# A change to a kernel

A Trainium2 kernel in raw Bass. Each change is traced through the code before it is run; then its result is given, and at the end why.

## The inputs

The reference program's inputs, by name, type and shape:

~~~text
x: float32 [8, 100, 256]
ctx_1024: float32 [8, 361, 256]
L0_attn_Win_f: float32 [1024, 256]
L0_attn_convw_f: float32 [512, 4]
L0_attn_convb_f: float32 [512]
L0_attn_Wx_f: float32 [80, 512]
L0_attn_Wdt_f: float32 [512, 16]
L0_attn_bdt_f: float32 [512]
L0_attn_Alog_f: float32 [512, 32]
L0_attn_Dp_f: float32 [512]
L0_attn_Wout_f: float32 [256, 512]
L0_attn_ln_g_f: float32 [256]
L0_attn_ln_b_f: float32 [256]
L0_attn_Win_b: float32 [1024, 256]
L0_attn_convw_b: float32 [512, 4]
L0_attn_convb_b: float32 [512]
L0_attn_Wx_b: float32 [80, 512]
L0_attn_Wdt_b: float32 [512, 16]
L0_attn_bdt_b: float32 [512]
L0_attn_Alog_b: float32 [512, 32]
L0_attn_Dp_b: float32 [512]
L0_attn_Wout_b: float32 [256, 512]
L0_attn_ln_g_b: float32 [256]
L0_attn_ln_b_b: float32 [256]
L0_attn_Wfuse: float32 [256, 512]
L0_attn_bfuse: float32 [256]
L0_xattn_Wv: float32 [256, 256]
L0_xattn_Wk: float32 [256, 256]
L0_xattn_Wq: float32 [256, 256]
L0_xattn_Wo: float32 [256, 256]
L0_xattn_bo: float32 [256]
L0_ffn_Wg: float32 [256, 8]
L0_ffn_W1: float32 [8, 256, 1024]
L0_ffn_b1: float32 [8, 1024]
L0_ffn_W2: float32 [8, 1024, 256]
L0_ffn_b2: float32 [8, 256]
L0_ffn_Ws1: float32 [256, 1024]
L0_ffn_bs1: float32 [1024]
L0_ffn_Ws2: float32 [1024, 256]
L0_ffn_bs2: float32 [256]
~~~

## The kernel

This version passes the check below. Parts that the changes do not touch are left out, as marked.

~~~python
from contextlib import ExitStack
import numpy as np
import concourse.bass as bass
from concourse import mybir
F32 = mybir.dt.float32
F32R = mybir.dt.float32r
BF16 = mybir.dt.bfloat16
I32 = mybir.dt.int32
U32 = mybir.dt.uint32
ALU = mybir.AluOpType
ACT = mybir.ActivationFunctionType
AX = mybir.AxisListType
P = 128
B, L, D = 8, 100, 256
T = B * L
KD = D // P
DI = 2 * D
CT = DI // P
N = 32
R = D // 16
TAPS = 4
S = 361
KT = -(-S // P)
SE = S + S % 2
SL = S - (KT - 1) * P
H = 16
HD = D // H
HT = H // KD
F = 1024
FT = F // P
E = 8
# ... lines 32 to 35 left out
Q = 2
BQ = B // Q
TQ = T // Q
DIRS = 2
PADS = 4
# ... lines 41 to 50 left out
SCALED_SLOTS, SB_DECAYS = 2, 2
# ... lines 52 to 55 left out
GROUPS = H // 2
# ... lines 57 to 71 left out
SHARED_LAG, HIDDEN_SLOTS, FETCHED_EARLY = 2, 4, 2
ROUTE_CONSTS = 16
KEY_BANK, HEAD_BANK = 7, 6
# ... lines 75 to 85 stand in the diff
SILU_EARLY = 2
MIX_EARLY = ((0, 0), (0, 1), (0, 2), (0, 3), (1, 0), (1, 1))
# ... lines 88 to 92 left out
V_TAP, V_CONVB, V_BDT, V_D, V_ALOG = 0, TAPS, TAPS + 1, TAPS + 2, TAPS + 3
# ... lines 94 to 109 left out
def products_of(d):
    early = [("z", c) for c in range(CT) if d == 0 and c < SILU_EARLY]
# ... lines 112 to 117 left out
def bank_jobs():
    jobs = []
# ... lines 120 to 142 left out
    turns(0, 1)
    jobs.append((("fuse", 0), "v"))
# ... lines 145 to 155 stand in the diff
    return jobs
JOBS = bank_jobs()
JOB = {key: n for n, (key, _) in enumerate(JOBS)}
# ... lines 159 to 161 left out
def decoder_layer(nc, x, ctxT, winT, wxT, wdtT, woutT, vec, ln_g, ln_b, wfuseT, bfuse,
                  wqT, wkT, wvT, woT, bo, wg, w1, b1, w2, b2, out):
    stack = ExitStack()
    with stack:
        def sb(name, shape, dt=F32, scope=stack):
            return scope.enter_context(nc.sbuf_tensor(name, shape, dt))
        def sem(name):
# ... lines 169 to 176 stand in the diff
        xn_tok = sb("xn_tok", [L, B, D])
        stats = sb("stats", [L, DIRS * B, 6])
# ... lines 179 to 201 left out
        early = ExitStack()
# ... lines 203 to 223 left out
        rows_dram = [nc.dram_tensor(f"rows{d}", [2, N, T], F32, kind="Internal").ap() for d in range(DIRS)]
        mixer.close()
        late = ExitStack()
        mix_pair = [[(dt_sb, dtu)[h // 2][d][0:L, 2 * (h % 2):2 * (h % 2) + 2, 0:D] for h in range(B // 2)]
                    for d in range(DIRS)]
# ... lines 229 to 236 stand in the diff
        wq_sb, wk_sb, wv_sb, wo_sb = (sb(n, [P, KD, D], scope=attn) for n in ("wq_sb", "wk_sb", "wv_sb", "wo_sb"))
        wk_part, wv_part = ([sb(f"{w}_{n}", [P, KD, D], F32R, scope=attn) for n in "hl"] for w in ("wk", "wv"))
        v_sb = [sb(f"v{r}", [P, KT, H // PAR, VW], scope=attn) for r in range(2)]
        probs = [sb(f"probs{r}", [L, 2, KT * P], scope=attn) for r in range(2)]
# ... lines 241 to 248 left out
        def in_place(name, shape):
            with ExitStack() as first:
                raw = sb(f"{name}_raw", shape, scope=first)
# ... lines 252 to 259 left out
        before = sb("before", [L, L], BF16, scope=moe)
# ... lines 261 to 272 left out
        xn3_part = [sb(f"xn3_{n}", [P, KD, T], F32R, scope=moe) for n in "hl"]
# ... lines 274 to 316 left out
        mixw_in = sem("mixw_in")
        bias_in = sem("bias_in")
# ... lines 319 to 324 stand in the diff
        route_consts = sem("route_consts")
        blanks_stored = sem("blanks_stored")
# ... lines 327 to 363 left out
        job_done = sem("job_done")
        copied = {"a": sem("copied_by_act"), "v": sem("copied_by_dve")}
# ... lines 366 to 399 left out
        y_summed = sem("y_summed")
        last_product = sem("last_product")
# ... lines 402 to 409 stand in the diff
        k_high = sem("k_high")
        kv_split = sem("kv_split")
        ctx_split = sem("ctx_split")
        k_done = sem("k_done")
        v_done = sem("v_done")
        k_copied = sem("k_copied")
        v_copied = sem("v_copied")
        scores_ready = sem("scores_ready")
# ... lines 418 to 437 left out
        def bank(key):
            shift = FIRST_BANK + (len(MIX_EARLY) if JOB[key] > LAST_OF_MIXER else 0)
            return ps[:, (JOB[key] + shift) % 8, :]
        def job_bank_free(eng, key):
            before = JOB[key] - 8
            if before >= 0:
                eng.wait_ge(copied[OWNER[before]], COPIED[before])
        def job_result(eng, key):
            eng.wait_ge(job_done, JOB[key] + 1)
        def job_copied(eng, key):
            eng.wait_ge(copied[OWNER[JOB[key]]], COPIED[JOB[key]])
        def chunk(q):
            return slice(q * TQ, (q + 1) * TQ)
        def pair(h):
            return slice(2 * h, 2 * h + 2)
        def tile(k):
            return slice(k * P, (k + 1) * P)
        def head_at(pos):
# ... lines 456 to 461 stand in the diff
            return probsT[g // 2 % 2][g % 2 * 2 + i]
        def turned_probs_free(eng, b, g):
            step = STEPS_OF * b + g // 2
            if step >= 2:
                eng.wait_ge(pv_done, step - 1)
# ... lines 467 to 478 left out
        def _(sp):
# ... lines 480 to 499 left out
            def load_row(to, signal, which, i):
                d, q, _, n = place(i)
                sp.dma_start(to[:], rows_dram[d][which, n:n + 1, chunk(q)].rearrange("o t -> (o t)")
                             .partition_broadcast(P)).then_inc(signal, 16)
# ... lines 504 to 511 left out
            for i in range(STEPS):
# ... lines 513 to 516 left out
                if on_pool(ahead) and ahead < STEPS:
                    if ahead // POOL_EVERY >= B_SLOTS:
# ... lines 519 to 528 stand in the diff
                             w1[at].rearrange("e (k p) f -> p (e k) f", p=P)).then_inc(signal, 16)
                sp.dma_start(to[:, B1_AT:WP], b1[at].rearrange("e p f -> p (e f)")).then_inc(signal, 16)
# ... lines 531 to 536 stand in the diff
            sp.dma_start(b1_shared[:], b1[E]).then_inc(shared_in, 16)
            sp.dma_start(shared_raw[:, W2_AT:B1_AT].rearrange("p (f d) -> p f d", f=FT),
# ... lines 539 to 554 stand in the diff
                if turn > 0:
                    sp.wait_ge(tile_silu, FT * turn)
# ... lines 557 to 575 left out
            sp.dma_start(out.rearrange("b l d -> (b l) d"), sums[FIRST_ROW:FIRST_ROW + T]).then_inc(out_stored, 16)
            sp.wait_ge(out_stored, 16)
        @block.gpsimd
        def _(pool):
            made = 0
            def fill(t, value):
                nonlocal made
                nc.gpsimd.memset(t, value).then_inc(consts, 1)
                made += 1
                pool.wait_ge(consts, made)
            def where(t, compare, value, base, pattern, step):
                nonlocal made
                nc.gpsimd.affine_select(out=t, in_=t, compare_op=compare, fill=value, base=base, pattern=pattern,
                                        channel_multiplier=step).then_inc(consts, 1)
                made += 1
# ... lines 591 to 599 stand in the diff
            fill(row_sel[:], 0.0)
            for part in range(3):
                where(row_sel[:], ALU.not_equal, 1.0, -part * N, [[-1, N]], 1)
# ... lines 603 to 607 left out
            def pool_inflow(i):
                d, q, cp, _ = place(i)
# ... lines 610 to 617 left out
            def state_times_c(i):
# ... lines 619 to 621 left out
                nc.gpsimd.tensor_tensor(st, st, c_row[i % C_SLOTS][:].unsqueeze(1).broadcast_to([P, CP, TQ]),
                                        ALU.mult).then_inc(product_ready, 1)
            pool.wait_ge(dtu_ready, DIRS * CT)
            for i in range(STEPS - 1):
                if on_pool(i + POOL_AHEAD) and i + POOL_AHEAD < STEPS:
                    pool_inflow(i + POOL_AHEAD)
# ... lines 628 to 658 stand in the diff
                ins.then_inc(route_consts, 1)
# ... lines 660 to 673 left out
            constant(nc.gpsimd.affine_select(out=up_to[:], in_=up_to[:], compare_op=ALU.is_ge, fill=0.0, base=0,
                                             pattern=[[1, E], [-1, E]], channel_multiplier=0))
            constant(nc.gpsimd.iota(level[:], [[P, LEVELS]], base=0, channel_multiplier=0,
# ... lines 677 to 697 stand in the diff
                nc.gpsimd.tensor_tensor(low[:], hidden_raw[u % HIDDEN_SLOTS][:], high[:].bitcast(F32), ALU.subtract
# ... lines 699 to 735 left out
        def _(act):
# ... lines 737 to 740 left out
            def copy_out(key, dst, src, func=ACT.Copy, **how):
                job_result(act, key)
                nc.scalar.activation(dst, src, func, **how).then_inc(copied["a"], 1)
# ... lines 744 to 888 left out
            def copy_mixed(d, k, q):
                j, key = d * KD + k, ("mixT", d, k, q)
                turn = reverse if d else seqs
                copy_out(key, seqs(xT[:, j, chunk(q)]), turn(bank(key)[:, 0:TQ]), ACT.Identity,
                         scale=lng_sb[:, j:j + 1], bias=lnb_sb[:, j:j + 1])
# ... lines 894 to 896 left out
            root(Q + MIX_NORMS, B + BQ)
# ... lines 898 to 920 stand in the diff
                    nc.scalar.activation(probs[g % 2][:, j, 0:S], ps[0:L, g % 2 * 2 + j, 0:S], ACT.Exp,
                                         bias=neg_max[:, r, h:h + 1], accum_out=mass[:, r, h:h + 1]
                                         ).then_inc(probs_ready, 1)
            def copy_probs(b, g):
                act.wait_ge(probsT_ready, GROUPS * b + (g + 1))
# ... lines 926 to 928 left out
            def attend_step(b, s):
                for g in (2 * s, 2 * s + 1):
                    if (b, g) == (B - 1, ROOT_AT):
                        root(2 * Q + MIX_NORMS + 1, 0, B - 1)
# ... lines 933 to 947 stand in the diff
            for k in range(KD):
                job_result(act, ("xn3T", k, 0))
# ... lines 950 to 956 left out
            for u in range(UNITS):
                q, ft = divmod(u, FT)
                raw = hidden_raw[u % HIDDEN_SLOTS]
# ... lines 960 to 965 left out
                nc.scalar.activation(hidden_part[u % HIDDEN_SLOTS][0][:], raw[:], ACT.Copy).then_inc(hidden_high, 1)
# ... lines 967 to 1010 left out
        def _(pe):
# ... lines 1012 to 1031 left out
            def three(to, w, x, first, last):
                for n, (i, j) in enumerate(((0, 0), (0, 1), (1, 0))):
                    mm = nc.tensor.matmul(to, w[i], x[j], start=(first and n == 0), stop=(last and n == 2))
                return mm
# ... lines 1036 to 1178 left out
            def turn_mixed(d, q):
                pe.wait_ge(xn_ready, B + (B if d == 0 else B + (q + 1) * BQ))
# ... lines 1181 to 1189 left out
            turn_mixed(0, 1)
            fuse(0)
# ... lines 1192 to 1198 stand in the diff
                    turned(("xn2T", k, q), lambda b: xn_tok[:, b, tile(k)])
            def queries(q):
                for k in range(KD):
# ... lines 1202 to 1262 stand in the diff
                        m, j, par = head_at(pos)
                        mm = nc.tensor.matmul(ps[j * QUAD:(j + 1) * QUAD, HEAD_BANK, m * L:(m + 1) * L],
                                              v_sb[r][0:size, kt, m * QUADS + j, par * HD:par * HD + QUAD],
                                              turned_probs(b, pos // 2, pos % 2)[0:size, kt * L:(kt + 1) * L],
                                              start=(par == 0 and kt == 0), stop=(par == PAR - 1 and kt == KT - 1))
# ... lines 1268 to 1280 stand in the diff
                                          stop=(m == KD - 1))
                mm.then_inc(wo_done, 1)
            def attend_step(b, s):
                for g in (2 * s, 2 * s + 1):
# ... lines 1285 to 1289 left out
                        weigh_values(before, before % 2, (s - 1) % STEPS_OF)
                    if b > 0 and g == MASS_AT:
# ... lines 1292 to 1318 stand in the diff
                for s in range(STEPS_OF):
                    attend_step(b, s)
            weigh_values(B - 1, (B - 1) % 2, STEPS_OF - 1)
            spread_mass(B - 1)
            def turn_x3(q):
                pe.wait_ge(xn_ready, (1 + DIRS + 1) * B + (q + 1) * BQ)
# ... lines 1325 to 1463 left out
        def _(dve):
# ... lines 1465 to 1483 left out
            def norm_root(at, size):
                nonlocal norms
                norms += 1
                cols = slice(at, at + size)
                dve.wait_ge(std_ready, norms)
                step(nc.vector.reciprocal(rstd[:, cols], std[:, cols]))
            def norm_apply(at, src, dst):
                nc.vector.tensor_scalar(dst, src, moments[:, at, 0:1], rstd[:, at:at + 1],
                                        ALU.subtract, ALU.mult).then_inc(xn_ready, 1)
# ... lines 1493 to 1508 left out
            def copy_out(key, dst, src):
                job_result(dve, key)
                nc.vector.tensor_copy(dst, src).then_inc(copied["v"], 1)
# ... lines 1512 to 1516 left out
            for q in range(Q):
                for k in range(KD):
                    job_copied(dve, ("xnT", k, q))
                    nc.vector.tensor_copy(seqs(xT[:, KD + k, chunk(q)]), reverse(xT[:, k, chunk(q)])
# ... lines 1521 to 1528 stand in the diff
                                                  ALU.mult)
                ins.then_inc(diag_ready, 1)
# ... lines 1531 to 1534 left out
            for d in range(DIRS):
                for c in range(CT):
# ... lines 1537 to 1540 left out
                    padded, to = u_pad[g % PADS], seqs(u_sb[d][:, c, :])
                    for k in range(TAPS - 1):
                        tap = vec_sb[d][:, c, V_TAP + k:V_TAP + k + 1]
                        ins = nc.vector.scalar_tensor_tensor(to, padded[:, :, k:k + L], tap, to, ALU.mult, ALU.add)
                        if k < TAPS - 2:
                            step(ins)
                    ins.then_inc(conv_ready, 1)
# ... lines 1548 to 1551 left out
            def step_size(d, c):
# ... lines 1553 to 1557 left out
                nc.vector.tensor_tensor(e, e, v, ALU.subtract).then_inc(soft_ready, 1)
                dve.wait_ge(soft_ready, g)
                nc.vector.tensor_tensor(l, l, e, ALU.add).then_inc(dt_ready, 1)
                dve.wait_ge(dt_ready, g)
                dve.wait_ge(u_ready, g)
                nc.vector.tensor_tensor(e, l, u_sb[d][:, c, :], ALU.mult).then_inc(dtu_ready, 1)
# ... lines 1564 to 1658 left out
            def copy_mixed(d, q):
# ... lines 1660 to 1662 left out
                nc.vector.tensor_scalar(seqs(xT[:, j, chunk(q)]), turn(bank(key)[:, 0:TQ]), lng_sb[:, j:j + 1],
                                        lnb_sb[:, j:j + 1], ALU.mult, ALU.add).then_inc(copied["v"], 1)
# ... lines 1665 to 1672 left out
            def add_fused(h):
                job_result(dve, ("fuse", h))
                x_pair = x_tok[:, pair(h), :].rearrange("l b d -> l (b d)")
                nc.vector.tensor_tensor(x_pair, x_pair, bank(("fuse", h))[0:L, :], ALU.add
                                        ).then_inc(copied["v"], 1)
            dve.wait_ge(bias_added, 1)
            for q in range(Q):
# ... lines 1680 to 1683 left out
                job_copied(dve, ("fuse", h))
# ... lines 1685 to 1710 stand in the diff
                                        AX.X, ALU.max, negate=True).then_inc(max_ready, 1)
            def copy_probs(b, g):
                dve.wait_ge(probsT_ready, GROUPS * b + (g + 1))
                turned_probs_free(dve, b, g)
                nc.vector.tensor_copy(turned_probs(b, g, 0)[:], ps[:, 4, 0:KT * L]).then_inc(probsT_copied[0], 1)
            def invert_mass(b):
                dve.wait_ge(probs_ready, 2 * GROUPS * (b + 1))
# ... lines 1718 to 1736 left out
            def add_attention(b):
# ... lines 1738 to 1740 left out
                nc.vector.tensor_tensor(x2, x2, ps[0:L, KEY_BANK, 0:D], ALU.add).then_inc(x2_ready, 1)
            def attend_step(b, s):
                nonlocal steps
                for g in (2 * s, 2 * s + 1):
# ... lines 1745 to 1764 left out
                    if (b, g) == (B - 1, ROOT_AT):
                        norm_root(0, B - 1)
                        for j in range(BQ):
# ... lines 1768 to 1788 stand in the diff
            for j in range(BQ, B - 1):
                norm_apply(j, x_tok[:, j, :], rows_src[:, j, 0:D])
            copy_heads(B - 1)
            normalise_heads(B - 1)
            for k in range(KD):
                dve.wait_ge(xn3_high, k + 1)
                nc.vector.tensor_tensor(xn3_part[1][:, k, chunk(0)], bank(("xn3T", k, 0))[:, 0:TQ],
                                        xn3_part[0][:, k, chunk(0)].bitcast(F32), ALU.subtract).then_inc(xn3_low[0], 1)
# ... lines 1797 to 1949 left out
        rows = np.concatenate([c.reshape(DI, -1) for c in columns], axis=1)
# ... lines 1951 to 1992 left out
~~~

## The check

Each version is built for the chip and then run in the instruction-level simulator with its race detector on. The run must end, and the outputs must be finite and agree with the reference within bounds. A version can fail by a data race, a semaphore race, a deadlock, NaN or inf, wrong values, a read of memory that it has not written, or a refusal by the build. The simulator fills memory that was never written with NaN and refuses most reads of bytes that still belong to an earlier tile.

## Change 1, to the kernel above

~~~diff
--- before.py
+++ after.py
@@ -75,11 +75,15 @@
 QUAD = 32
 PAR = QUAD // HD
 VW = 3 * HD
-HEAD_CONSTS = 5
-MASS_AT, PROJECT_AT, KEYS_AT, VALUES_AT = 1, 2, (3, 4), (5, 6)
+HEAD_CONSTS = 2
+MASS_AT, PROJECT_AT, VALUES_AT = 1, 2, (3, 4)
 QUADS = P // QUAD
-FIRST_KEYS, FIRST_VALUES = (0, 1), (4, 5)
-CONSTS = 10 + E
+BLOCK = P // 2
+STACKED = 3 * HD
+STACKS = H // 2
+KEYS_HIGH, KEYS_LOW, QUERIES_HIGH, QUERIES_LOW = (0, 1), 2, (0, 2), 1
+FIRST_BATCHES = 2
+CONSTS = 7 + E
 TURNS = 2
 MIXW, MOEW = 16 * 9, 16 * 2
 FIRST_BANK = 4
@@ -145,11 +149,20 @@
     turns(1, 1)
     for h in range(1, B // 2):
         jobs.append((("fuse", h), "v"))
+    for m in range(KD):
+        jobs.append((("kT", 0, m), "v"))
     for q in range(Q):
         for k in range(KD):
-            jobs.append((("xn2T", k, q), "v" if q else "a"))
+            jobs.append((("xn2T", k, q), "a"))
+        if q == 0:
+            jobs.append((("v", 0, 1), "a"))
+        else:
+            for m in range(KD):
+                jobs.append((("kT", 1, m), "v"))
         for m in range(KD):
             jobs.append((("qT", m, q), "v"))
+        for b, part in (((0, 0),), ((1, 1), (1, 0)))[q]:
+            jobs.append((("v", b, part), "v" if b else "a"))
     for q in range(Q):
         for k in range(KD):
             jobs.append((("xn3T", k, q), "v" if q else "a"))
@@ -169,8 +182,6 @@
             return stack.enter_context(nc.semaphore(name))
         ps = stack.enter_context(nc.psum_tensor("ps", [P, 8, BANK], F32))
         ident = sb("ident", [P, P])
-        head_mask = sb("head_mask", [P, HT])
-        par_mask = sb("par_mask", [P, PAR])
         one = sb("one", [P, 1])
         prefer = sb("prefer", [L, E])
         x_tok = sb("x_tok", [L, B, D])
@@ -229,8 +240,12 @@
         mix_tok = [[mix_pair[d][b // 2][:, b % 2, :] for b in range(B)] for d in range(DIRS)]
         attn = ExitStack()
         xn2T = sb("xn2T", [P, KD, T], scope=attn)
-        q_part = [[sb(f"q_{n}{i}", [P, KD, T], F32R, scope=attn) for n in "hl"] for i in range(PAR)]
-        kT_part = [[sb(f"kT_{n}{r}", [P, KD, SE], F32R, scope=attn) for n in "hl"] for r in range(2)]
+        q_part = [sb(f"q_{n}", [P, KD, T], F32R, scope=attn) for n in "hl"]
+        kT_part = [sb(f"kT_{n}", [P, KD, SE], F32R, scope=attn) for n in "hl"]
+        q_stack = sb("q_stack", [P, STACKS, T], F32R, scope=attn)
+        k_stack = [sb(f"k_stack{r}", [P, STACKS, SE], F32R, scope=attn) for r in range(2)]
+        q_rows = nc.dram_tensor("q_rows", [H, STACKED, T], F32, kind="Internal").ap()
+        k_rows = [nc.dram_tensor(f"k_rows{r}", [H, STACKED, SE], F32, kind="Internal").ap() for r in range(2)]
         probsT = [[sb(f"probsT{r}{j}", [P, KT * L], scope=attn) for j in range(QUADS)] for r in range(2)]
         ctx_sb = [sb(f"ctx{r}", [P, KD, S], scope=attn) for r in range(2)]
         ctx_part = [[sb(f"ctx_{n}{r}", [P, KD, SE], F32R, scope=attn) for n in "hl"] for r in range(2)]
@@ -319,6 +334,7 @@
         xT_reversed = sem("xT_reversed")
         gate_ready = sem("gate_ready")
         attnw_in = sem("attnw_in")
+        wo_in = sem("wo_in")
         ctx_in = [sem(f"ctx_in{r}") for r in range(2)]
         moew_in = sem("moew_in")
         shared_in = sem("shared_in")
@@ -402,8 +418,10 @@
         mix_done = sem("mix_done")
         mix_copied = sem("mix_copied")
         y_gated = sem("y_gated")
-        probs_zeroed = sem("probs_zeroed")
-        mask_ready = sem("mask_ready")
+        q_stored = [sem(f"q_stored{q}") for q in range(Q)]
+        k_stored = [[sem(f"k_stored_{n}{r}") for r in range(2)] for n in ("high", "low")]
+        q_stacked = [sem(f"q_stacked{q}") for q in range(Q)]
+        k_stacked = [sem(f"k_stacked{r}") for r in range(2)]
         v_zeroed = sem("v_zeroed")
         inv_rows_ready = sem("inv_rows_ready")
         q_high = sem("q_high")
@@ -456,6 +474,38 @@
             m, rest = divmod(pos, HT)
             par, j = divmod(rest, P // QUAD)
             return m, j, par
+        def block_rows(i):
+            return slice(i * BLOCK, i * BLOCK + STACKED)
+        def keys_at(b, g):
+            if g == GROUPS - 1 and b + 2 < B:
+                return b + 2, 0
+            if g == 0 and 1 <= b < B - 1:
+                return b + 1, 1
+            return None
+        def values_at(b, g):
+            return (b + 1, VALUES_AT.index(g)) if g in VALUES_AT and 1 <= b < B - 1 else None
+        def keys_done(eng, b, m):
+            if b < FIRST_BATCHES:
+                job_result(eng, ("kT", b, m))
+            else:
+                eng.wait_ge(k_done, KD * (b - FIRST_BATCHES) + m + 1)
+        def keys_copied(eng, b, m):
+            if b < FIRST_BATCHES:
+                job_copied(eng, ("kT", b, m))
+            else:
+                eng.wait_ge(k_copied, KD * (b - FIRST_BATCHES) + m + 1)
+        def values_done(eng, b):
+            if b < FIRST_BATCHES:
+                job_result(eng, ("v", b, 0))
+            else:
+                eng.wait_ge(v_done, 2 * (b - FIRST_BATCHES) + 2)
+        def values_copied(eng, b):
+            if b < FIRST_BATCHES:
+                job_copied(eng, ("v", b, 0))
+            else:
+                eng.wait_ge(v_copied, 2 * (b - FIRST_BATCHES) + 2)
+        def key_tile(kt):
+            return slice(kt * P, min((kt + 1) * P, S))
         def group(b, g):
             return (b, b % 2, g) if g < GROUPS else (b + 1, (b + 1) % 2, g - GROUPS)
         def turned_probs(b, g, i):
@@ -519,10 +569,15 @@
                         sp.wait_ge(pool_inflow_ready, ahead // POOL_EVERY - B_SLOTS + 1)
                     load_b_row(ahead)
             job_result(sp, ("mix", DIRS - 1, B // 2 - 1))
-            for w_dram, w_sbuf in ((wqT, wq_sb), (wkT, wk_sb), (wvT, wv_sb), (woT, wo_sb)):
+            for w_dram, w_sbuf in ((wkT, wk_sb), (wvT, wv_sb), (wqT, wq_sb)):
                 sp.dma_start(w_sbuf[:], w_dram.rearrange("(k p) e -> p k e", p=P)).then_inc(attnw_in, 16)
             for b in range(2):
                 sp.dma_start(ctx_sb[b][:], ctxT[b].rearrange("(k p) s -> p k s", p=P)).then_inc(ctx_in[b], 16)
+            by_head = woT.rearrange("(m a j e) d -> a j e m d", a=PAR, j=QUADS, e=HD)
+            for j in range(QUADS):
+                for par in range(PAR):
+                    at = (j * PAR + par) * HD
+                    sp.dma_start(wo_sb[at:at + HD], by_head[par, j]).then_inc(wo_in, 16)
             def load_first(to, e, signal):
                 at = bass.ds(e, 1)
                 sp.dma_start(to[:, W1_AT:W2_AT].rearrange("p (k f) -> p k f", k=KD),
@@ -531,6 +586,35 @@
             def load_second(to, e, signal):
                 sp.dma_start(to[:, W2_AT:B1_AT].rearrange("p (f d) -> p f d", f=FT),
                              w2[bass.ds(e, 1)].rearrange("e (f p) d -> p (e f) d", p=P)).then_inc(signal, 16)
+            def store_part(rows, parts, at, signal):
+                for m in range(KD):
+                    heads = rows[m * HT:(m + 1) * HT, at * HD:(at + 1) * HD, :]
+                    sp.dma_start(heads, parts[:, m, :].bitcast(F32)).then_inc(signal, 16)
+            def store_keys(b):
+                r = b % 2
+                if b >= 2:
+                    sp.wait_ge(k_stacked[r], 16 * 2 * (b // 2))
+                sp.wait_ge(k_high, KD * (b + 1))
+                for at in KEYS_HIGH:
+                    store_part(k_rows[r], kT_part[0], at, k_stored[0][r])
+                keys_copied(sp, b, KD - 1)
+                store_part(k_rows[r], kT_part[1], KEYS_LOW, k_stored[1][r])
+            def store_queries(q):
+                rows, high, low = (t[:, :, chunk(q)] for t in (q_rows, *q_part))
+                sp.wait_ge(q_high, KD * (q + 1))
+                for at in QUERIES_HIGH:
+                    store_part(rows, high, at, q_stored[q])
+                job_copied(sp, ("qT", KD - 1, q))
+                store_part(rows, low, QUERIES_LOW, q_stored[q])
+            def load_context(b):
+                sp.wait_ge(ctx_split, 2 * (b - 1))
+                sp.dma_start(ctx_sb[b % 2][:], ctxT[b].rearrange("(k p) s -> p k s", p=P)).then_inc(ctx_in[b % 2], 16)
+            load_context(2)
+            store_keys(0)
+            store_queries(0)
+            store_keys(1)
+            load_context(3)
+            store_queries(1)
             job_copied(sp, ("fuse", B // 2 - 1))
             sp.dma_start(shared_raw[:, W1_AT:W2_AT].rearrange("p (k f) -> p k f", k=KD),
                          w1[E].rearrange("(k p) f -> p k f", p=P)).then_inc(shared_in, 16)
@@ -539,16 +623,15 @@
                          w2[E].rearrange("(f p) d -> p f d", p=P)).then_inc(shared_in, 16)
             sp.dma_start(wg_sb[:], wg.rearrange("(k p) e -> p k e", p=P)).then_inc(moew_in, 16)
             sp.dma_start(b2_sb[:], b2).then_inc(moew_in, 16)
+            for b in range(FIRST_BATCHES, B):
+                store_keys(b)
+                if b + 2 < B:
+                    load_context(b + 2)
             sp.wait_ge(route_consts, ROUTE_CONSTS)
             for rows in (slice(0, FIRST_ROW), slice(FIRST_ROW + T, ROWS)):
                 blanks = blank_rows[0:rows.stop - rows.start]
                 sp.dma_start(token_rows[rows], blanks).then_inc(blanks_stored, 16)
                 sp.dma_start(sums[rows], blanks[:, 0:D]).then_inc(blanks_stored, 16)
-            with sp.Fori(1, B // 2) as i:
-                for r in range(2):
-                    sp.wait_ge(ctx_split, 4 * i + (2 * r - 2))
-                    sp.dma_start(ctx_sb[r][:], ctxT[bass.ds(2 * i + r, 1)].rearrange("b (k p) s -> p (b k) s", p=P)
-                                 ).then_inc(ctx_in[r], 16)
             def load_weights(k):
                 r, turn = k % W_SLOTS, k - W_SLOTS + 1
                 e = sp.value_load(expert_of[0:1, k:k + 1], min_val=0, max_val=E - 1)
@@ -591,9 +674,6 @@
                 pool.wait_ge(consts, made)
             fill(ident[:], 0.0)
             where(ident[:], ALU.not_equal, 1.0, 0, [[-1, P]], 1)
-            fill(head_mask[:], HD ** -0.5)
-            where(head_mask[:], ALU.is_ge, 0.0, 0, [[-HD, HT]], 1)
-            where(head_mask[:], ALU.is_ge, 0.0, HD - 1, [[HD, HT]], -1)
             fill(one[:], 1.0)
             for e in range(E):
                 fill(prefer[:, e:e + 1], float(E - e))
@@ -628,31 +708,55 @@
                 state_times_c(i)
             def split_into(part, raw, done, count):
                 high, low = part
-                ones_of = one[:].unsqueeze(2) if len(raw.shape) == 3 else one[:]
+                ones_of = one[:]
+                for _ in raw.shape[2:]:
+                    ones_of = ones_of.unsqueeze(2)
                 nc.gpsimd.tensor_tensor(high, raw, ones_of.broadcast_to(raw.shape), ALU.mult).then_inc(done, 1)
                 pool.wait_ge(done, count + 1)
                 nc.gpsimd.tensor_tensor(low, raw, high.bitcast(F32), ALU.subtract).then_inc(done, 1)
-            def split_context(b, r, loads):
-                pool.wait_ge(ctx_in[r], 16 * loads)
-                if not isinstance(b, int) or b >= 2:
-                    pool.wait_ge(v_done, 2 * b - 2)
+            def split_context(b):
+                r = b % 2
+                pool.wait_ge(ctx_in[r], 16 * (b // 2 + 1))
+                if b >= 2:
+                    values_done(pool, b - 2)
                 split_into([part[:, :, 0:S] for part in ctx_part[r]], ctx_sb[r][:], ctx_split, 2 * b)
+            def load_stack(to, rows, signal):
+                for i in range(2):
+                    nc.gpsimd.dma_start(to[block_rows(i)], rows[i::2].rearrange("t r s -> r t s")).then_inc(signal, 16)
+            def stack_keys(b):
+                r = b % 2
+                if b >= 2:
+                    pool.wait_ge(scores_ready, GROUPS * (b - 1))
+                pool.wait_ge(k_stored[0][r], 16 * 4 * (b // 2 + 1))
+                pool.wait_ge(k_stored[1][r], 16 * 2 * (b // 2 + 1))
+                load_stack(k_stack[r], k_rows[r], k_stacked[r])
+            def stack_queries(q):
+                pool.wait_ge(q_stored[q], 16 * 6)
+                load_stack(q_stack[:, :, chunk(q)], q_rows[:, :, chunk(q)], q_stacked[q])
             job_result(pool, ("mix", DIRS - 1, B // 2 - 1))
             for r in range(2):
                 nc.gpsimd.memset(v_sb[r][:], 0.0).then_inc(v_zeroed, 1)
-            pool.wait_ge(attnw_in, 16 * 4)
-            for n, (part, raw) in enumerate(((wk_part, wk_sb), (wv_part, wv_sb))):
-                split_into([t[:] for t in part], raw[:], kv_split, 2 * n)
+            pool.wait_ge(attnw_in, 16 * 3)
+            split_into([t[:] for t in wk_part], wk_sb[:], kv_split, 0)
+            heads_of = dict(a=PAR, j=QUADS, e=HD)
+            raw = wv_sb[:].rearrange("p k d -> p (k d)").rearrange("p (x a j e) -> p a x j e", **heads_of)
+            parts = [t[:].rearrange("p k d -> p (k d)").rearrange("p (x j a e) -> p a x j e", **heads_of)
+                     for t in wv_part]
+            for par in range(PAR):
+                split_into([t[:, par] for t in parts], raw[:, par], kv_split, 2 * (par + 1))
             for r in range(2):
                 for part in ctx_part[r]:
                     nc.gpsimd.memset(part[:, :, S:].bitcast(F32), 0.0).then_inc(kv_split, 1)
             for b in range(2):
-                split_context(b, b, 1)
-            for r in range(2):
-                nc.gpsimd.memset(probs[r][:, :, S:], 0.0).then_inc(probs_zeroed, 1)
+                split_context(b)
+            stack_keys(0)
+            stack_queries(0)
             pool.wait_ge(xn_ready, (1 + DIRS + 1) * B)
             nc.gpsimd.tensor_tensor(x_tok[:], x_tok[:], bias_tok[:, 1:2, :].broadcast_to([L, B, D]), ALU.add
                                     ).then_inc(bias_added, 1)
+            stack_keys(1)
+            split_context(2)
+            stack_queries(1)
             set_up = 0
             def constant(ins):
                 nonlocal set_up
@@ -677,21 +781,19 @@
                                     allow_small_or_imprecise_dtypes=True))
             constant(nc.gpsimd.iota(tile_no[:], [[1, TILES]], base=0, channel_multiplier=0,
                                     allow_small_or_imprecise_dtypes=True))
+            split_context(3)
             pool.wait_ge(shared_in, W1_LOADED + 16)
             shared_out = shared_raw[:, W2_AT:B1_AT]
             constant(nc.gpsimd.memset(share[:], SHARED))
             constant(nc.gpsimd.tensor_tensor(shared_out, shared_out, share[:].broadcast_to([P, FT * D]), ALU.mult))
             assert set_up == ROUTE_CONSTS
+            stack_keys(2)
             for n, cols in enumerate((slice(W1_AT, W2_AT), slice(W2_AT, B1_AT))):
                 split_into([part[:, cols] for part in shared_part], shared_raw[:, cols], shared_split, 2 * n)
-            split_context(2, 0, 2)
-            def prepare(b, r, next_loads):
-                split_context(b + 1, 1 - r, next_loads)
-            job_copied(pool, ("qT", KD - 1, Q - 1))
-            with pool.Fori(1, B // 2 - 1) as i:
-                prepare(2 * i, 0, i + 1)
-                prepare(2 * i + 1, 1, i + 2)
-            prepare(B - 2, 0, B // 2)
+            for b in range(3, B):
+                stack_keys(b)
+                if b + 1 < B:
+                    split_context(b + 1)
             def low_hidden(u):
                 high, low = hidden_part[u % HIDDEN_SLOTS]
                 pool.wait_ge(hidden_high, u + 1)
@@ -898,23 +1000,42 @@
             copy_mixed(1, 0, 1)
             def high_queries(m, q):
                 job_result(act, ("qT", m, q))
-                for i in range(PAR):
-                    ins = nc.scalar.activation(q_part[i][0][:, m, chunk(q)], bank(("qT", m, q))[:, 0:TQ],
-                                               ACT.Identity, scale=par_mask[:, i:i + 1])
-                ins.then_inc(q_high, 1)
-            act.wait_ge(mask_ready, 1)
+                nc.scalar.activation(q_part[0][:, m, chunk(q)], bank(("qT", m, q))[:, 0:TQ], ACT.Copy,
+                                     scale=HD ** -0.5).then_inc(q_high, 1)
+            def high_keys(b, m):
+                keys_done(act, b, m)
+                if b:
+                    act.wait_ge(k_stored[0][(b - 1) % 2], 16 * 4 * ((b + 1) // 2))
+                src = bank(("kT", b, m))[:, 0:SE] if b < FIRST_BATCHES else ps[:, KEY_BANK, 0:SE]
+                nc.scalar.activation(kT_part[0][:, m, :], src, ACT.Copy).then_inc(k_high, 1)
+            def first_values(part):
+                size, tiles = ((P, (0, 1)), (SL, (2,)))[part]
+                job_result(act, ("v", 0, part))
+                for n, kt in enumerate(tiles):
+                    to = v_sb[0][0:size, kt].rearrange("p h (c e) -> p h c e", e=HD)[:, :, 0:VW // HD:2, :]
+                    ins = nc.scalar.activation(to, bank(("v", 0, part))[0:size, n * D:(n + 1) * D].rearrange(
+                        "p (h c e) -> p h c e", c=PAR, e=HD), ACT.Copy)
+                ins.then_inc(copied["a"], 1)
             root(Q + MIX_NORMS + 1, 0)
+            for m in range(KD):
+                high_keys(0, m)
             for k in range(KD):
                 copy_out(("xn2T", k, 0), xn2T[:, k, chunk(0)], bank(("xn2T", k, 0))[:, 0:TQ])
             root(Q + MIX_NORMS + 2, BQ)
+            act.wait_ge(v_zeroed, 2)
+            first_values(1)
             for m in range(KD):
                 high_queries(m, 0)
-            def high_keys(b, r, m, at=KEY_BANK):
-                act.wait_ge(k_done, 2 * b + (m + 1))
-                nc.scalar.activation(kT_part[r][0][:, m, :], ps[:, at, 0:SE], ACT.Copy).then_inc(k_high, 1)
+            first_values(0)
+            for k in range(KD):
+                copy_out(("xn2T", k, 1), xn2T[:, k, chunk(1)], bank(("xn2T", k, 1))[:, 0:TQ])
+            for m in range(KD):
+                high_keys(1, m)
+            for m in range(KD):
+                high_queries(m, 1)
             def exponentials(b, r, g):
                 act.wait_ge(max_ready, GROUPS * b + (g + 1))
-                if not isinstance(b, int) or GROUPS * b + g >= 2:
+                if GROUPS * b + g >= 2:
                     act.wait_ge(probsT_ready, GROUPS * b + (g - 1))
                 for j in range(2):
                     h = 2 * g + j
@@ -933,15 +1054,10 @@
                     copy_probs(b, g)
                     if group(b, g + 2)[0] < B:
                         exponentials(*group(b, g + 2))
-                    if g in KEYS_AT and b + 1 < B:
-                        high_keys(b + 1, (b + 1) % 2, KEYS_AT.index(g))
-            for m in range(KD):
-                high_keys(0, 0, m, FIRST_KEYS[m])
-            act.wait_ge(probs_zeroed, 2)
+                    if keys_at(b, g):
+                        high_keys(*keys_at(b, g))
             exponentials(0, 0, 0)
             exponentials(0, 0, 1)
-            for m in range(KD):
-                high_queries(m, 1)
             for b in range(B):
                 for s in range(STEPS_OF):
                     attend_step(b, s)
@@ -1192,7 +1308,7 @@
             turn_mixed(1, 1)
             for h in range(1, B // 2):
                 fuse(h)
-            pe.wait_ge(attnw_in, 16 * 4)
+            pe.wait_ge(attnw_in, 16 * 3)
             def turn_x2(q):
                 pe.wait_ge(xn_ready, (1 + DIRS) * B + (q + 1) * BQ)
                 for k in range(KD):
@@ -1202,61 +1318,73 @@
                     job_copied(pe, ("xn2T", k, q))
                 for m in range(KD):
                     product(("qT", m, q), P, TQ, [(wq_sb[:, k, tile(m)], xn2T[:, k, chunk(q)]) for k in range(KD)])
-            def keys(b, r, m, at=KEY_BANK):
+            def keys(b, m):
                 if m == 0:
                     pe.wait_ge(ctx_split, 2 * b + 2)
-                    if not isinstance(b, int) or b > 1:
+                if b < FIRST_BATCHES:
+                    key = ("kT", b, m)
+                    job_bank_free(pe, key)
+                    to, done = bank(key)[:, 0:SE], job_done
+                else:
+                    to, done = ps[:, KEY_BANK, 0:SE], k_done
+                    if m == 0:
+                        values_copied(pe, b - 1)
+                    else:
+                        keys_copied(pe, b, m - 1)
+                for k in range(KD):
+                    mm = three(to, [part[:, k, tile(m)] for part in wk_part],
+                               [part[:, k, :] for part in ctx_part[b % 2]], k == 0, k == KD - 1)
+                mm.then_inc(done, 1)
+            def values(b, part):
+                if b < FIRST_BATCHES:
+                    key = ("v", b, part)
+                    job_bank_free(pe, key)
+                    to, done = bank(key), job_done
+                else:
+                    to, done = ps[:, KEY_BANK, :], v_done
+                    if part == 0:
                         pe.wait_ge(x2_ready, b - 1)
-                elif at == KEY_BANK:
-                    pe.wait_ge(k_copied, 2 * b + m)
-                for k in range(KD):
-                    mm = three(ps[:, at, 0:SE], [part[:, k, tile(m)] for part in wk_part],
-                               [part[:, k, :] for part in ctx_part[r]], k == 0, k == KD - 1)
-                mm.then_inc(k_done, 1)
-            def values(b, r, part, at=KEY_BANK):
-                if at == KEY_BANK:
-                    if part == 0:
-                        pe.wait_ge(k_copied, 2 * b + KD)
                     else:
-                        pe.wait_ge(v_copied, 2 * b + part)
+                        pe.wait_ge(v_copied, 2 * (b - FIRST_BATCHES) + part)
                 for kt in ((0, 1), (2,))[part]:
                     size = P if kt < KT - 1 else SL
                     for k in range(KD):
-                        mm = three(ps[0:size, at, kt % 2 * D:(kt % 2 + 1) * D],
-                                   [part[:, k, kt * P:kt * P + size] for part in ctx_part[r]],
+                        mm = three(to[0:size, kt % 2 * D:(kt % 2 + 1) * D],
+                                   [part[:, k, kt * P:kt * P + size] for part in ctx_part[b % 2]],
                                    [part[:, k, :] for part in wv_part], k == 0, k == KD - 1)
-                mm.then_inc(v_done, 1)
+                mm.then_inc(done, 1)
             def scores(b, r, g):
-                m = 2 * g // HT
-                if g % (GROUPS // KD) == 0:
-                    pe.wait_ge(k_copied, 2 * b + (m + 1))
-                if not isinstance(b, int) or GROUPS * b + g >= 2:
+                if g == 0:
+                    pe.wait_ge(k_stacked[r], 16 * 2 * (b // 2 + 1))
+                    if b % BQ == 0:
+                        pe.wait_ge(q_stacked[b // BQ], 16 * 2)
+                if GROUPS * b + g >= 2:
                     pe.wait_ge(probs_ready, 2 * GROUPS * b + (2 * g - 2))
-                for n, (hi, lo) in enumerate(((0, 0), (0, 1), (1, 0))):
-                    for i in range(2):
-                        _, j, par = head_at(2 * g + i)
-                        rows = slice(j * QUAD, (j + 1) * QUAD)
-                        mm = nc.tensor.matmul(ps[0:L, g % 2 * 2 + i, 0:SE],
-                                              q_part[par][hi][rows, m, b * L:(b + 1) * L],
-                                              kT_part[r][lo][rows, m, :], start=(n == 0), stop=(n == 2))
+                for i in range(2):
+                    mm = nc.tensor.matmul(ps[0:L, g % 2 * 2 + i, 0:SE],
+                                          q_stack[block_rows(i), g, b * L:(b + 1) * L],
+                                          k_stack[r][block_rows(i), g, :], start=True, stop=True)
                 mm.then_inc(scores_ready, 1)
             def turn_probs(b, g):
                 pe.wait_ge(probs_ready, 2 * GROUPS * b + (2 * g + 2))
-                if not isinstance(b, int) or GROUPS * b + g >= 1:
+                if GROUPS * b + g >= 1:
                     for by in probsT_copied:
                         pe.wait_ge(by, GROUPS * b + g)
                 for j in range(2):
                     for kt in range(KT):
-                        mm = nc.tensor.transpose(ps[:, 4 + j, kt * L:(kt + 1) * L], probs[g % 2][:, j, tile(kt)],
-                                                 ident[0:L, 0:L])
+                        cols = key_tile(kt)
+                        mm = nc.tensor.transpose(ps[0:cols.stop - cols.start, 4 + j, kt * L:(kt + 1) * L],
+                                                 probs[g % 2][:, j, cols], ident[0:L, 0:L])
                 mm.then_inc(probsT_ready, 1)
             def weigh_values(b, r, s):
                 for by in probsT_copied:
                     pe.wait_ge(by, GROUPS * b + 2 * s + 2)
                 if s == 0:
-                    pe.wait_ge(v_copied, 2 * b + 2)
+                    values_copied(pe, b)
                     if b > 0:
                         pe.wait_ge(heads_ready, b)
+                    else:
+                        values_copied(pe, 1)
                 for kt in range(KT):
                     size = P if kt < KT - 1 else SL
                     for pos in range(QUADS * s, QUADS * (s + 1)):
@@ -1268,13 +1396,14 @@
                 mm.then_inc(pv_done, 1)
             def spread_mass(b):
                 pe.wait_ge(inv_rows_ready, KD * (b + 1))
-                if b + 1 < B:
-                    pe.wait_ge(v_copied, 2 * b + 4)
+                if b + 2 < B:
+                    keys_copied(pe, b + 2, KD - 1)
                 for m in range(KD):
                     mm = nc.tensor.matmul(ps[:, KEY_BANK, m * L:(m + 1) * L],
                                           inv_rows[:, tile(m)], ident[0:L, 0:L], start=True, stop=True)
                 mm.then_inc(mass_spread, 1)
             def project_heads(b):
+                pe.wait_ge(wo_in, 16 * H // KD)
                 pe.wait_ge(headsT_copied, b + 1)
                 for m in range(KD):
                     mm = nc.tensor.matmul(ps[0:L, KEY_BANK, 0:D], headsT[:, m, :], wo_sb[:, m, :], start=(m == 0),
@@ -1292,27 +1421,28 @@
                         spread_mass(b - 1)
                     if b > 0 and g == PROJECT_AT:
                         project_heads(b - 1)
-                    if b + 1 < B and g in KEYS_AT:
-                        keys(b + 1, (b + 1) % 2, KEYS_AT.index(g))
-                    if b + 1 < B and g in VALUES_AT:
-                        values(b + 1, (b + 1) % 2, VALUES_AT.index(g))
+                    if keys_at(b, g):
+                        keys(*keys_at(b, g))
+                    if values_at(b, g):
+                        values(*values_at(b, g))
+            pe.wait_ge(kv_split, 6 + 4)
+            for m in range(KD):
+                keys(0, m)
             turn_x2(0)
+            values(0, 1)
             queries(0)
-            pe.wait_ge(kv_split, 4 + 4)
-            for m in range(KD):
-                keys(0, 0, m, FIRST_KEYS[m])
+            values(0, 0)
             turn_x2(1)
             for m in range(KD):
-                job_copied(pe, ("qT", m, 0))
-            pe.wait_ge(k_copied, KD)
-            scores(0, 0, 0)
-            scores(0, 0, 1)
+                keys(1, m)
+            queries(1)
             for k in range(KD):
                 job_copied(pe, ("xn2T", k, 1))
-            for part in range(2):
-                values(0, 0, part, FIRST_VALUES[part])
-            queries(1)
-            pe.wait_ge(v_copied, 2)
+            scores(0, 0, 0)
+            keys_copied(pe, 1, KD - 1)
+            scores(0, 0, 1)
+            for part in (1, 0):
+                values(1, part)
             for m in range(KD):
                 job_copied(pe, ("qT", m, 1))
             for b in range(B):
@@ -1521,8 +1651,6 @@
                                           ).then_inc(xT_reversed, 1)
             dve.wait_ge(vec_in, 16 * DIRS)
             dve.wait_ge(consts, HEAD_CONSTS)
-            nc.vector.tensor_reduce(par_mask[:], head_mask[:].rearrange("p (j r) -> p r j", r=PAR), AX.X, ALU.add
-                                    ).then_inc(mask_ready, 1)
             for d in range(DIRS):
                 for c in range(CT):
                     ins = nc.vector.tensor_scalar(diag_d[d][:, c, :], ident[:], vec_sb[d][:, c, V_D:V_D + 1], None,
@@ -1685,26 +1813,30 @@
                 norm_x(q)
             def low_queries(m, q):
                 dve.wait_ge(q_high, q * KD + m + 1)
-                for i in range(PAR):
-                    ins = nc.vector.scalar_tensor_tensor(
-                        q_part[i][1][:, m, chunk(q)], bank(("qT", m, q))[:, 0:TQ], par_mask[:, i:i + 1],
-                        q_part[i][0][:, m, chunk(q)].bitcast(F32), ALU.mult, ALU.subtract)
-                ins.then_inc(copied["v"], 1)
-            dve.wait_ge(mask_ready, 1)
-            for m in range(KD):
-                low_queries(m, 0)
-            def low_keys(b, r, m, at=KEY_BANK):
-                dve.wait_ge(k_high, 2 * b + (m + 1))
-                nc.vector.tensor_tensor(kT_part[r][1][:, m, :], ps[:, at, 0:SE],
-                                        kT_part[r][0][:, m, :].bitcast(F32), ALU.subtract).then_inc(k_copied, 1)
-            def copy_values(b, r, part, at=KEY_BANK):
-                dve.wait_ge(v_done, 2 * b + (part + 1))
+                nc.vector.scalar_tensor_tensor(
+                    q_part[1][:, m, chunk(q)], bank(("qT", m, q))[:, 0:TQ], HD ** -0.5,
+                    q_part[0][:, m, chunk(q)].bitcast(F32), ALU.mult, ALU.subtract).then_inc(copied["v"], 1)
+            def low_keys(b, m):
+                dve.wait_ge(k_high, KD * b + m + 1)
+                if b:
+                    dve.wait_ge(k_stored[1][(b - 1) % 2], 16 * 2 * ((b + 1) // 2))
+                early = b < FIRST_BATCHES
+                src = bank(("kT", b, m))[:, 0:SE] if early else ps[:, KEY_BANK, 0:SE]
+                nc.vector.tensor_tensor(kT_part[1][:, m, :], src, kT_part[0][:, m, :].bitcast(F32), ALU.subtract
+                                        ).then_inc(copied["v"] if early else k_copied, 1)
+            def copy_values(b, part):
                 size, tiles = ((P, (0, 1)), (SL, (2,)))[part]
+                if b < FIRST_BATCHES:
+                    job_result(dve, ("v", b, part))
+                    src, done = bank(("v", b, part)), copied["v"]
+                else:
+                    dve.wait_ge(v_done, 2 * (b - FIRST_BATCHES) + part + 1)
+                    src, done = ps[:, KEY_BANK, :], v_copied
                 for n, kt in enumerate(tiles):
-                    to = v_sb[r][0:size, kt].rearrange("p h (c e) -> p h c e", e=HD)[:, :, 0:VW // HD:2, :]
-                    ins = nc.vector.tensor_copy(to, ps[0:size, at, n * D:(n + 1) * D].rearrange(
+                    to = v_sb[b % 2][0:size, kt].rearrange("p h (c e) -> p h c e", e=HD)[:, :, 0:VW // HD:2, :]
+                    ins = nc.vector.tensor_copy(to, src[0:size, n * D:(n + 1) * D].rearrange(
                         "p (h c e) -> p h c e", c=PAR, e=HD))
-                ins.then_inc(v_copied, 1)
+                ins.then_inc(done, 1)
             def maxima(b, r, g):
                 dve.wait_ge(scores_ready, GROUPS * b + (g + 1))
                 nc.vector.tensor_reduce(neg_max[:, r, 2 * g:2 * g + 2], ps[0:L, g % 2 * 2:g % 2 * 2 + 2, 0:S],
@@ -1768,21 +1900,23 @@
                             norm_apply(j, x_tok[:, j, :], rows_src[:, j, 0:D])
                     if g == GROUPS - 1:
                         invert_mass(b)
-                    if b + 1 < B and g in KEYS_AT:
-                        low_keys(b + 1, (b + 1) % 2, KEYS_AT.index(g))
-                    if b + 1 < B and g in VALUES_AT:
-                        copy_values(b + 1, (b + 1) % 2, VALUES_AT.index(g))
+                    if keys_at(b, g):
+                        low_keys(*keys_at(b, g))
+                    if values_at(b, g):
+                        copy_values(*values_at(b, g))
             for m in range(KD):
-                low_keys(0, 0, m, FIRST_KEYS[m])
-            for k in range(KD):
-                copy_out(("xn2T", k, 1), xn2T[:, k, chunk(1)], bank(("xn2T", k, 1))[:, 0:TQ])
+                low_keys(0, m)
+            for m in range(KD):
+                low_queries(m, 0)
+            for m in range(KD):
+                low_keys(1, m)
+            for m in range(KD):
+                low_queries(m, 1)
             maxima(0, 0, 0)
             maxima(0, 0, 1)
             dve.wait_ge(v_zeroed, 2)
-            for part in range(2):
-                copy_values(0, 0, part, FIRST_VALUES[part])
-            for m in range(KD):
-                low_queries(m, 1)
+            for part in (1, 0):
+                copy_values(1, part)
             for b in range(B):
                 for s in range(STEPS_OF):
                     attend_step(b, s)
~~~

### Trace

**1. Hunks.**
- Constants: `HEAD_CONSTS` 2, `CONSTS` 7+E, `STACKED` 48, `BLOCK` 64.
- Jobs: `kT` and `v` of batches 0 and 1 join the bank rotation.
- The masks are dropped.
- New buffers: single `q_part` and `kT_part`, `q_stack`, `k_stack`, DRAM `q_rows` and `k_rows`.
- New semaphores: `wo_in`, `q_stored`, `k_stored`, `q_stacked`, `k_stacked`.
- Schedule helpers.
- SP: permuted `wo_sb` load, part stores, unrolled context loads.
- Pool: permuted `wv_part`, stack loads, no `probs` memset.
- ACT, PE, DVE: single-matmul scores, trimmed transposes, a new prologue.

**2. Simple counts.** Three `consts` increments go: 5→2 and 10→7. `attnw_in` has three DMAs and both waits are 48. `wo_in` has 8 DMAs, and `16 * H // KD` = 128. `kv_split` gets 2+2+2 increments with inner waits 1, 3, 5, plus four memsets, giving `6 + 4`.

**3. Job order and banks.** The job count before this point is left out. The old waits place the first post-fuse job in bank 0: keys went to 0,1 after `xn2T` q0, scores to 2,3 after `qT` q0, values to 4,5 after `xn2T` q1. The new banks follow.
- kT0: 0,1. xn2T q0: 2,3. v(0,1): 4. qT q0: 5,6. v(0,0): 7.
- xn2T q1: 0,1. kT1: 2,3. qT q1: 4,5. v(1,1): 6. v(1,0): 7.

That is 16 jobs instead of 8, so `xn3T` keeps banks 0–3. PE issues in this order. ACT copies xn2T q0, v(0,1), v(0,0), xn2T q1. DVE copies kT0, qT0, kT1, qT1, v(1,1), v(1,0). Both sequences match `JOBS`.

**4. Are fixed banks free on first use?**
- `scores(0,0,0)` writes 0,1 after `job_copied(pe, ("xn2T", k, 1))`.
- `scores(0,0,1)` writes 2,3 after `keys_copied(pe, 1, KD - 1)`.
- `turn_probs` writes 4,5 after `job_copied(pe, ("qT", m, 1))`.
- Bank 6 is covered by `values_copied(pe, 1)` in `weigh_values`.

**5. Bank 7 over time.**
- (0,7): keys(2,0) waits for `values_copied(1)`.
- (1,0): keys(2,1) waits for `k_copied` 1.
- (1,1): `spread_mass(0)` waits for `k_copied` 2.
- (1,2): `project_heads(0)` waits for `headsT_copied`.
- (1,3): values(2,0) waits for `x2_ready` 1.
- (1,4): values(2,1) waits for `v_copied` 1.
- (1,7): keys(3,0) waits for `v_copied` 2.

`spread_mass(6)` has no key wait. The previous use is values(7,1), read by DVE at (6,4). `inv_rows_ready` belongs to `invert_mass(6)` at (6,7) or later; its increment line is left out. The Trainium skill, "PSUM — Partial Sum Buffer", states the VectorE queue is strict FIFO, which puts that read first.

**6. Can the single `kT_part` be overwritten early?**
- Against the store DMAs: ACT waits on `k_stored[0][(b-1)%2]` for 64·((b+1)//2). That is b=1 slot 0 at 64, b=2 slot 1 at 64, b=3 slot 0 at 128, b=7 slot 0 at 256. Four DMAs per batch give exactly these. DVE mirrors it at 32 per batch.
- Against DVE's read of the high part in `low_keys(b-1)`: for b=2, PE has passed `keys_copied(pe, 1, KD - 1)`. For b≥3 it has passed the wait in `spread_mass(b-3)`.
- For b=1, `xn2T` q1 reuses kT0's banks, eight jobs later, and precedes keys(1). The body of `turned`, where the bank-free wait would stand, is left out. `queries(0)` and `values(0,0)` wait only on older jobs, so this edge is not shown in the printed lines.

**7. DRAM rows and stacks.**
- `store_keys(b≥2)` waits for `k_stacked[r]` 32·(b//2), the previous load out of `k_rows[r]`.
- `stack_keys(b)` waits for both `k_stored` totals and for `scores_ready` 8(b−1), which is all scores of batch b−2.
- PE waits for 32·(b//2+1), and for `q_stacked` 32 at b=0 and b=4.
- `q_stored[q]` gets 4+2 DMAs, total 96.

Could the next round's DMAs fill a count early? Slot increments for batch b come after `k_stacked` (Pool's waits passed), `k_high` (ACT's) and `keys_copied` (DVE's). Every wait is on a full total.

**8. Deadlock?**
- SP runs context 2 (`ctx_split` 2), keys 0, queries 0, keys 1, context 3, queries 1. ACT's `high_keys(1)` needs only the keys-0 stores.
- Pool's `xn_ready` 32 needs the second root, which follows `high_keys(0)`. That needs PE's keys(0), dependent on `kv_split` and `ctx_split` only.
- `split_context(3)` needs v(1,0), issued after `scores(0,0,·)`, whose stacks Pool issued earlier.
- Steady state: `stack_keys(3)` needs keys(3,1) at (2,0). `split_context(4)` follows and is needed at (2,7). Its `v_done` 2 came at (1,4).
- Last trip: keys(7) runs at (5,7) and (6,0), and scores(7,0) is expected two groups ahead, at (6,6).

No cycle appears.

**9. Context buffers.** `load_context(b)` waits for `ctx_split` 2(b−1), the split of b−2 from the same slot. `split_context(b)` waits for `values_done(b-2)`. The same skill page states matmuls complete in program order, so keys(b−2) has finished too. `v_sb` is rewritten at (b,3) or later, after values(b+1), which follows the last `weigh_values(b-1)`. ACT's `first_values` follows `v_zeroed` 2.

**10. Values.**
- Query rows are high, low, high and key rows are high, high, low. The sum is hh+lh+hl, the old three terms. The 0.25 scale enters both query parts.
- `rows[i::2]` puts head 2g+i in slot g, so position equals head.
- `head_at(pos)` gives pos = 8m+4par+j. `wv_part` column (m,j,a,e) comes from raw (m,a,j,e), which is head 8m+4a+j, landing in `v_sb` at h=4m+j, c=a.
- The output partition is 32j+16par+e, and `wo_sb[at:at+HD]` with `at=(2j+par)·16` receives `by_head[par,j]`.
- The position-to-partition map is unchanged, so `inv_rows` still fits.

**11. Unwritten bytes.** `probs[:, :, S:]` is no longer read, since `key_tile(2)` is 256:361. `copy_probs` still reads 128 partitions × 300 columns of banks 4,5. Partitions 105–127 of columns 200:300 hold `qT(m,1)` output (128×400), which is written and finite, and `weigh_values` reads only `0:size`. Key column 361 comes from the zeroed `ctx_part` column. Stack partitions 48–63 and 112–127 are never read.

**12. Legality and space.**
- The F32→F32R loads are issued from GpSimd, as the Trainium skill, "DMA: Bandwidth & Descriptors", requires for that cast.
- The SP stores are F32 to F32 through the bitcast.
- The scores use 48 rows from partition 0 or 64, and the two row tiles write different banks.
- The Pool split has three free dimensions, [4,4,16], all in SBUF.
- Whether an [8,16,·] destination may pair with a [128,·] source is builder behaviour; the Trainium skill does not say.
- SBUF grows from 25,600+11,584 to 38,400+28,960 bytes per partition, about 30,176 more. The total cannot be formed from the printed lines.

**13. Weighing.** No printed line yields a fault. The riskiest new access is the reuse of `kT_part`. It is closed against the DMAs by `act.wait_ge(k_stored[0][(b - 1) % 2], ...)` and against DVE by the `keys_copied` waits, with the b=1 edge in unprinted code. The remaining risks are a build refusal over space or DMA shapes. The forecast is a pass.

Verdict before the run: it passes the check (chance of passing: 72 in 100).

### Result

The version passed the check. It also gave the right result on a Trainium2 chip.

## Why change 1 passed

A near version read memory that it had not written, or went out of bounds:

~~~text
RuntimeError: Attempt to read data for sbuf tensor q_stack (id: 75) accessed memory that's potentially conflicting with
  - q_stack_loaded (line 179, 
~~~

From that version to this one (the hunks that bear on the fault; 8 others are left out):

~~~diff
--- before.py
+++ after.py
@@ -242,13 +243,8 @@
         q_part = [sb(f"q_{n}", [P, KD, T], F32R, scope=attn) for n in "hl"]
         kT_part = [sb(f"kT_{n}", [P, KD, SE], F32R, scope=attn) for n in "hl"]
-        def stack_of(name, shape):
-            with ExitStack() as first:
-                loaded = sb(f"{name}_loaded", shape, scope=first)
-            return loaded, sb(name, shape, F32R, scope=attn)
-        q_loaded, q_stack = stack_of("q_stack", [P, STACKS, T])
-        k_loaded, k_stack = zip(*(stack_of(f"k_stack{r}", [P, STACKS, SE]) for r in range(2)))
-        q_dram = [nc.dram_tensor(f"q_rows_{n}", [KD * P, T], F32, kind="Internal").ap() for n in "hl"]
-        k_dram = [[nc.dram_tensor(f"k_rows_{n}{r}", [KD * P, SE], F32, kind="Internal").ap() for n in "hl"]
-                  for r in range(2)]
+        q_stack = sb("q_stack", [P, STACKS, T], F32R, scope=attn)
+        k_stack = [sb(f"k_stack{r}", [P, STACKS, SE], F32R, scope=attn) for r in range(2)]
+        q_rows = nc.dram_tensor("q_rows", [H, STACKED, T], F32, kind="Internal").ap()
+        k_rows = [nc.dram_tensor(f"k_rows{r}", [H, STACKED, SE], F32, kind="Internal").ap() for r in range(2)]
         probsT = [[sb(f"probsT{r}{j}", [P, KT * L], scope=attn) for j in range(QUADS)] for r in range(2)]
         ctx_sb = [sb(f"ctx{r}", [P, KD, S], scope=attn) for r in range(2)]
@@ -591,43 +587,33 @@
                 sp.dma_start(to[:, W2_AT:B1_AT].rearrange("p (f d) -> p f d", f=FT),
                              w2[bass.ds(e, 1)].rearrange("e (f p) d -> p (e f) d", p=P)).then_inc(signal, 16)
-            def stack_part(rows, to, starts, signal):
-                by_block = rows.rearrange("(t c i) s -> c i t s", c=2, i=HD)
-                for at in starts:
-                    for i in range(2):
-                        sp.dma_start(to[block_rows(i, at, HD)], by_block[i]).then_inc(signal, 16)
-            def stack_keys(b):
+            def store_part(rows, parts, at, signal):
+                for m in range(KD):
+                    heads = rows[m * HT:(m + 1) * HT, at * HD:(at + 1) * HD, :]
+                    sp.dma_start(heads, parts[:, m, :].bitcast(F32)).then_inc(signal, 16)
+            def store_keys(b):
                 r = b % 2
                 if b >= 2:
-                    sp.wait_ge(k_stacked[r], 16 * 6 * (b // 2))
-                    sp.wait_ge(scores_ready, GROUPS * (b - 1))
+                    sp.wait_ge(k_stacked[r], 16 * 2 * (b // 2))
                 sp.wait_ge(k_high, KD * (b + 1))
-                sp.dma_start(k_dram[r][0].rearrange("(m p) s -> p m s", p=P), kT_part[0][:].bitcast(F32)).then_inc(k_stored[0], 16)
+                for at in KEYS_HIGH:
+                    store_part(k_rows[r], kT_part[0], at, k_stored[0][r])
                 keys_copied(sp, b, KD - 1)
-                sp.dma_start(k_dram[r][1].rearrange("(m p) s -> p m s", p=P), kT_part[1][:].bitcast(F32)).then_inc(k_stored[1], 16)
-                sp.wait_ge(k_stored[0], 16 * (b + 1))
-                stack_part(k_dram[r][0], k_loaded[r], (0, 2 * HD), k_stacked[r])
-                sp.wait_ge(k_stored[1], 16 * (b + 1))
-                stack_part(k_dram[r][1], k_loaded[r], (HD,), k_stacked[r])
-            def stack_queries(q):
-                rows = [part[:, chunk(q)] for part in q_dram]
+                store_part(k_rows[r], kT_part[1], KEYS_LOW, k_stored[1][r])
+            def store_queries(q):
+                rows, high, low = (t[:, :, chunk(q)] for t in (q_rows, *q_part))
                 sp.wait_ge(q_high, KD * (q + 1))
-                sp.dma_start(rows[0].rearrange("(m p) t -> p m t", p=P), q_part[0][:, :, chunk(q)].bitcast(F32)
-                             ).then_inc(q_stored[0], 16)
+                for at in QUERIES_HIGH:
+                    store_part(rows, high, at, q_stored[q])
                 job_copied(sp, ("qT", KD - 1, q))
-                sp.dma_start(rows[1].rearrange("(m p) t -> p m t", p=P), q_part[1][:, :, chunk(q)].bitcast(F32)
-                             ).then_inc(q_stored[1], 16)
-                sp.wait_ge(q_stored[0], 16 * (q + 1))
-                stack_part(rows[0], q_loaded[:, :, chunk(q)], (0, HD), q_stacked[q])
-                sp.wait_ge(q_stored[1], 16 * (q + 1))
-                stack_part(rows[1], q_loaded[:, :, chunk(q)], (2 * HD,), q_stacked[q])
+                store_part(rows, low, QUERIES_LOW, q_stored[q])
             def load_context(b):
                 sp.wait_ge(ctx_split, 2 * (b - 1))
                 sp.dma_start(ctx_sb[b % 2][:], ctxT[b].rearrange("(k p) s -> p k s", p=P)).then_inc(ctx_in[b % 2], 16)
             load_context(2)
-            stack_keys(0)
-            stack_queries(0)
-            stack_keys(1)
+            store_keys(0)
+            store_queries(0)
+            store_keys(1)
             load_context(3)
-            stack_queries(1)
+            store_queries(1)
             job_copied(sp, ("fuse", B // 2 - 1))
             sp.dma_start(shared_raw[:, W1_AT:W2_AT].rearrange("p (k f) -> p k f", k=KD),
@@ -735,4 +721,17 @@
                     values_done(pool, b - 2)
                 split_into([part[:, :, 0:S] for part in ctx_part[r]], ctx_sb[r][:], ctx_split, 2 * b)
+            def load_stack(to, rows, signal):
+                for i in range(2):
+                    nc.gpsimd.dma_start(to[block_rows(i)], rows[i::2].rearrange("t r s -> r t s")).then_inc(signal, 16)
+            def stack_keys(b):
+                r = b % 2
+                if b >= 2:
+                    pool.wait_ge(scores_ready, GROUPS * (b - 1))
+                pool.wait_ge(k_stored[0][r], 16 * 4 * (b // 2 + 1))
+                pool.wait_ge(k_stored[1][r], 16 * 2 * (b // 2 + 1))
+                load_stack(k_stack[r], k_rows[r], k_stacked[r])
+            def stack_queries(q):
+                pool.wait_ge(q_stored[q], 16 * 6)
+                load_stack(q_stack[:, :, chunk(q)], q_rows[:, :, chunk(q)], q_stacked[q])
             job_result(pool, ("mix", DIRS - 1, B // 2 - 1))
             for r in range(2):
@@ -1350,7 +1356,7 @@
             def scores(b, r, g):
                 if g == 0:
-                    pe.wait_ge(k_stacked[r], 16 * 6 * (b // 2 + 1))
+                    pe.wait_ge(k_stacked[r], 16 * 2 * (b // 2 + 1))
                     if b % BQ == 0:
-                        pe.wait_ge(q_stacked[b // BQ], 16 * 6)
+                        pe.wait_ge(q_stacked[b // BQ], 16 * 2)
                 if GROUPS * b + g >= 2:
                     pe.wait_ge(probs_ready, 2 * GROUPS * b + (2 * g - 2))
~~~

The exposed place is the new score operands. The matmul in `scores` reads `q_stack[block_rows(i), g, b * L:(b + 1) * L]` and `k_stack[r][block_rows(i), g, :]`, so those bytes must be written under those names first.

The near version's `stack_of` allocated an F32 `q_stack_loaded`, freed it, and put the F32R `q_stack` over the same bytes. SP's `stack_part` DMAs wrote only `q_loaded` and `k_loaded`. The message names that pair: a read of `q_stack` conflicting with `q_stack_loaded`. The deciding rule is the simulator's, shown by the message: it refuses a read of bytes that still belong to an earlier tile. The reader is likely `scores(0, 0, 0)`. What the alias would do on a chip: not run.

This version allocates `q_stack` and `k_stack` once as F32R, and `load_stack` writes them directly with `nc.gpsimd.dma_start(to[block_rows(i)], ...)`. The queue matters: the Trainium skill, "DMA: Bandwidth & Descriptors", states that a float32r destination always casts and that only GpSimd-issued DMAs cast. The two DMAs fill partitions 0–47 and 64–111, exactly what `block_rows` reads. PE waits for both: `pe.wait_ge(q_stacked[b // BQ], 16 * 2)` and `pe.wait_ge(k_stacked[r], 16 * 2 * (b // 2 + 1))`.

The trace in hindsight. Steps 7, 11 and 12 decided it: full-total waits on the stack loads, reads confined to loaded partitions, and the cast on GpSimd. No step named the alias hazard as such.

Step 8 says keys(0) is "dependent on `kv_split` and `ctx_split` only"; `keys` also waits in `job_bank_free(pe, key)`. That wait is on a job eight earlier, so no cycle follows. Step 8 also says `high_keys(1)` "needs only the keys-0 stores"; it first waits in `keys_done(act, b, m)` for PE's keys(1), and the run ended without a deadlock. Step 6 says `queries(0)` waits "only on older jobs"; it waits in `job_copied(pe, ("xn2T", k, q))` on jobs that follow kT0, but ACT copies those, so the step's conclusion about the DVE edge stands.

Step 3 inferred the banks from old waits. Step 5 (`inv_rows_ready`), step 6 (b=1), step 8 (the call site of `scores`) and step 10 (`inv_rows`) rested on left-out lines. The result settles step 12's doubts on SBUF space and the DMA shape pairing; the race detector reported nothing on the b=1 edge.

To carry over. When a change adds an SBUF operand filled by DMA, check that the DMA's destination is the very tensor name the matmul reads, over the same partitions. If the DMA writes that tensor as F32R, the load is a cast and has to be issued from GpSimd.
